# A change to a kernel

A Trainium2 kernel in raw Bass. Each change is traced through the code before it is run; then its result is given, and at the end why.

## The inputs

From the reference program:

~~~python
kernel_name = 'mk_conv_preact_d1_conv_nhwc256_78d74f'
_drawn_inputs = setup_inputs
def setup_inputs(seed: int = 0):
    np.random.seed(seed)
    _w = jnp.asarray
    def _rec_inputs():
        import jax
        import jax.numpy as jnp
        _gk = jax.random.key(seed)
        x = -0.0003929 + 0.9999 * jax.random.normal(jax.random.fold_in(_gk, 1), (1, 256, 256, 256), jnp.float32)
        return x
    x = _rec_inputs()
    def _L0_conv_setup():
        import jax, jax.numpy as jnp
        import numpy as np
        EPS = 1e-05
        def _to_heads(x, B, s, i, h, d):
            return jnp.transpose(x.reshape(B, s, i, h, d), (0, 2, 3, 1, 4))
        key = jax.random.key(seed)
        ks = jax.random.split(key, 8)
        B, s, i, c = (1, 256, 256, 256)
        h, d = (8, 32)
        m = jax.random.normal(ks[0], (B, s, i, c), dtype=jnp.float32)
        msa_mask = jnp.ones((B, s, i), dtype=jnp.float32)
        sc = 1.0 / np.sqrt(c)
        return {'m': m, 'msa_mask': msa_mask, 'ln_w': jnp.ones((c,), jnp.float32), 'ln_b': jnp.zeros((c,), jnp.float32), 'wq': jax.random.normal(ks[1], (h * d, c), jnp.float32) * sc, 'wk': jax.random.normal(ks[2], (h * d, c), jnp.float32) * sc, 'wv': jax.random.normal(ks[3], (h * d, c), jnp.float32) * sc, 'wg': jax.random.normal(ks[4], (h * d, c), jnp.float32) * sc, 'bg': jnp.zeros((h * d,), jnp.float32), 'wo': jax.random.normal(ks[5], (c, h * d), jnp.float32) * sc, 'bo': jnp.zeros((c,), jnp.float32)}
    _L0_conv_all = _L0_conv_setup()
    _L0_conv_in = {k: v for k, v in _L0_conv_all.items() if k in ('msa_mask', 'ln_w', 'ln_b', 'wq', 'wk', 'wv', 'wg', 'bg', 'wo', 'bo', )}
    del _L0_conv_all
    return {
        "x": x,
        "L0_conv_msa_mask": _L0_conv_in["msa_mask"],
        "L0_conv_ln_w": _L0_conv_in["ln_w"],
        "L0_conv_ln_b": _L0_conv_in["ln_b"],
        "L0_conv_wq": _L0_conv_in["wq"],
        "L0_conv_wk": _L0_conv_in["wk"],
        "L0_conv_wv": _L0_conv_in["wv"],
        "L0_conv_wg": _L0_conv_in["wg"],
        "L0_conv_bg": _L0_conv_in["bg"],
        "L0_conv_wo": _L0_conv_in["wo"],
        "L0_conv_bo": _L0_conv_in["bo"],
    }
def setup_inputs(seed=0):
    import zlib
    import numpy as np
    out = dict(_drawn_inputs(seed))
    spreads = {'L0_conv_ln_w': (1.0, 0.2),
     'L0_conv_ln_b': (0.0, 0.1),
     'L0_conv_bg': (0.0, 2.0),
     'L0_conv_bo': (0.0, 0.1)}
    factors = {}
    for name, (base, spread) in spreads.items():
        noise = np.random.default_rng([zlib.crc32(name.encode()), seed]).standard_normal(out[name].shape)
        drawn = base * np.exp(spread * noise) if base else spread * noise
        out[name] = jnp.asarray(drawn.astype(out[name].dtype))
    for name, factor in factors.items():
        out[name] = (out[name] * factor).astype(out[name].dtype)
    return out
~~~

## The kernel

This version passes the check below.

~~~python
import concourse.bass as bass
from concourse import mybir
import numpy as np
from contextlib import ExitStack
F32 = mybir.dt.float32
F32R = mybir.dt.float32r
F16 = mybir.dt.float16
BF16 = mybir.dt.bfloat16
ALU = mybir.AluOpType
ACT = mybir.ActivationFunctionType
X = mybir.AxisListType.X
P = 128
HEAD_DIM = 32
GROUPS = 32
GN_EPS = 1e-5
LN_EPS = 1e-5
MASKED = -1e9
TINY = 1e-30
STAT_TOKENS = 32
JOBS = [
    (0, "A", "zt", 0, 1), (0, "PV", "o", -1, 0), (0, "B", "v", 1, 0),
    (1, "A", "zt", 1, 1), (1, "PV", "o", 0, 0), (1, "B", "g", 0, 0),
    (2, "A", "ot", 1, -1), (2, "PV", "o", 1, 0), (2, "B", "g", 1, 0),
    (3, "A", "k", 0, 1), (3, "PV", "o", 2, 0), (3, "B", "q", 0, 1),
    (4, "A", "out", 1, -1), (4, "PV", "o", 3, 0),
    (5, "A", "ot", 0, 0), (5, "PV", "o", 4, 0), (5, "B", "q", 1, 1),
    (6, "A", "k", 1, 1), (6, "PV", "o", 5, 0), (6, "B", "v", 0, 1),
    (7, "A", "out", 0, 0), (7, "PV", "o", 6, 0),
]
PROLOGUE = [("zt", 0), ("zt", 1), ("q", 0), ("k", 0), ("q", 1), ("k", 1), ("v", 0)]
KINDS = ("zt", "q", "k", "v", "g", "o", "ot", "out")
PER_PAIR = {k: 8 if k == "o" else 2 for k in KINDS}
BANK = {(kind, number % 8 if kind == "o" else number): n % 2 for n, (_, _, kind, number, _) in enumerate(JOBS)}
def build_msa(nc, x, mask, ln_w, ln_b, wq, wk, wv, wg, bg, wo, bo, out):
    _, S, I, C = x.shape
    HD = wq.shape[0]
    NQ = S // P
    NC = C // P
    NM = HD // P
    NH = HD // HEAD_DIM
    PAIRS = I // 2
    CHUNKS = 8
    STAT_TILES = S * I // (P * STAT_TOKENS)
    GC = C // GROUPS
    MW = min(P, I)
    MT = I // MW
    assert (NQ, NC, NM, NH) == (2, 2, 2, 8) and PAIRS % 2 == 0 and PAIRS >= 4
    SCALE = float(HEAD_DIM) ** -0.5
    x_stat = x.rearrange("b (j r) i c -> (b j) (r i c)", j=STAT_TILES).rearrange("j (p n) -> j p n", p=P)
    x_cols = x.rearrange("b (q p) i c -> p (b q) i c", p=P)
    out_cols = out.rearrange("b (q p) i c -> p (b q) i c", p=P)
    ctx = ExitStack()
    with ctx:
        def sb(name, shape, dt=F32):
            return ctx.enter_context(nc.sbuf_tensor(name, shape, dt))
        def sem(name):
            return ctx.enter_context(nc.semaphore(name))
        ident = sb("ident", [P, P])
        mean_mat = sb("mean_mat", [P, P])
        minus_half = sb("minus_half", [P, 4])
        ln_eps = sb("ln_eps", [P, 4])
        half_col = sb("half_col", [P, 1])
        wait_carrier = sb("wait_carrier", [P, 1])
        lnw_row = sb("lnw_row", [P, C])
        lnb_row = sb("lnb_row", [P, C])
        bo_row = sb("bo_row", [P, C])
        bg_col = sb("bg_col", [P, NM])
        keep = sb("keep", [P, NQ, I])
        mask_bias = sb("mask_bias", [P, NQ, I])
        mask_bias_t = sb("mask_bias_t", [P, MT, S], BF16)
        column_hot = sb("column_hot", [P, MT * I], BF16)
        kept_min = sb("kept_min", [P, 1])
        kept_row = sb("kept_row", [1, P])
        masked_flag = sb("masked_flag", [1, 1], mybir.dt.int32)
        w_nat = {n: sb(f"w_nat_{n}", [P, NM, C]) for n in "qkvgo"}
        w_hi = {n: sb(f"w_hi_{n}", [P, NC, HD], F32R) for n in "qkvgo"}
        w_lo = {n: sb(f"w_lo_{n}", [P, NC, HD], F32R) for n in "qkvgo"}
        w_tmp = sb("w_tmp", [P, NM, C])
        bias = {n: sb(f"bias_{n}", [P, NM]) for n in "qkvg"}
        v_scale = sb("v_scale", [P, NM])
        v_rscale = sb("v_rscale", [P, NM])
        TILE = STAT_TOKENS * C
        xs_flat = sb("xs", [P, 2 * TILE])
        xs = xs_flat[:, :].rearrange("p (b n) -> p b n", b=2)
        gn_stats = sb("gn_stats", [P, GROUPS, STAT_TILES, 6])
        gn_part = sb("gn_part", [P, GROUPS, 2])
        gn_mean = sb("gn_mean", [P, GROUPS])
        gn_dev = sb("gn_dev", [P, GROUPS])
        gn_var = sb("gn_var", [P, GROUPS])
        gn_rstd = sb("gn_rstd", [P, GROUPS])
        gn_shift = sb("gn_shift", [P, GROUPS])
        gn_scale_row = sb("gn_scale_row", [P, C])
        gn_shift_row = sb("gn_shift_row", [P, C])
        placed = [0]
        def over_xs(*shape):
            n = int(np.prod(shape))
            placed[0] += n
            dims = {f"d{i}": d for i, d in enumerate(shape)}
            names = " ".join(dims)
            return xs_flat[:, placed[0] - n:placed[0]].rearrange(f"p ({names}) -> p {names}", **dims)
        xt = sb("xt", [P, 2, NQ, 2, C])
        xb = over_xs(2, NQ, 2, C)
        xn = sb("xn", [P, NQ * 2, C])
        z = over_xs(NQ, 2, C)
        row_stats = sb("row_stats", [P, NQ * 2, 6])
        row_mv = sb("row_mv", [P, NQ * 2, 2])
        row_rstd = sb("row_rstd", [P, NQ * 2])
        zt = [[sb(f"zt{part}{b}", [P, NC, 2 * S], F32R) for part in ("hi", "lo")] for b in range(2)]
        qt = [[sb(f"q{part}{b}", [P, NM, 2 * S], F32R) for part in ("hi", "lo")] for b in range(2)]
        kt = [[sb(f"k{part}{b}", [P, NM, 2 * S], F32R) for part in ("hi", "lo")] for b in range(2)]
        vt = [[sb(f"v{part}{b}", [P, 2, NQ, NH, HEAD_DIM + 1], F16) for part in ("hi", "lo")] for b in range(2)]
        gt = over_xs(2, NM, 2 * S)
        neg_max = sb("neg_max", [P, 2, 4])
        row_rsum = sb("row_rsum", [P, 4])
        probs = over_xs(2, 4, S)
        pt = [sb("pt_hi", [P, 2, 4, P], F16), sb("pt_lo", [P, 2, 4, P], F16)]
        o_rows = over_xs(2, NQ, HD)
        og = over_xs(NM, S)
        ogt = [sb("og_hi", [P, NM, S], F32R), sb("og_lo", [P, NM, S], F32R)]
        psum = ctx.enter_context(nc.psum_tensor("psum", [P, 8, 512], F32))
        logits = [psum[:, 2 * b:2 * b + 2, :] for b in range(2)]
        pt_psum = psum[:, 4:6, :]
        job_psum = [psum[:, 6, :], psum[:, 7, :]]
        s_const = sem("s_const")
        s_consts_loaded = sem("s_consts_loaded")
        s_weights_loaded = sem("s_weights_loaded")
        s_stat_x = [sem(f"s_stat_x{b}") for b in range(2)]
        s_stat_used = sem("s_stat_used")
        s_dve = sem("s_dve")
        s_pool = sem("s_pool")
        s_w_folded = sem("s_w_folded")
        s_w_transposed = sem("s_w_transposed")
        s_w_split = sem("s_w_split")
        s_gn_partial = sem("s_gn_partial")
        s_gn_summed = sem("s_gn_summed")
        s_gn_rows = sem("s_gn_rows")
        s_setup = sem("s_setup")
        s_gn_var = sem("s_gn_var")
        s_x = [sem(f"s_x{b}") for b in range(2)]
        s_stored = [sem(f"s_stored{b}") for b in range(2)]
        s_xb = sem("s_xb")
        s_affine = sem("s_affine")
        s_row_stats_own = sem("s_row_stats_own")
        s_row_stats = sem("s_row_stats")
        s_row_rstd = sem("s_row_rstd")
        s_z = sem("s_z")
        s_filled = {k: sem(f"s_{k}_filled") for k in KINDS}
        s_hi = {k: sem(f"s_{k}_hi") for k in ("zt", "q", "k", "v", "ot")}
        s_drained = {k: sem(f"s_{k}_drained") for k in KINDS}
        s_og_lo = sem("s_og_lo")
        s_gate = sem("s_gate")
        s_logits = sem("s_logits")
        s_max = sem("s_max")
        s_exp = sem("s_exp")
        s_pt = sem("s_pt")
        s_pt_hi = sem("s_pt_hi")
        s_pt_lo = sem("s_pt_lo")
        s_rsum = sem("s_rsum")
        block = ctx.enter_context(nc.Block())
        def bank_of(kind, number):
            return job_psum[BANK[kind, number]]
        def count(kind, number, pair):
            return pair * PER_PAIR[kind] + (number + 1)
        def over_pairs(eng, body):
            body(0, 0, 0, True, False)
            with eng.Fori(0, PAIRS // 2 - 1) as u:
                body(2 * u + 1, u, 1, False, False)
                body(2 * u + 2, u + 1, 0, False, False)
            body(PAIRS - 1, PAIRS // 2 - 1, 1, False, True)
        def jobs(slot, place, first, last):
            for s, pl, kind, number, dp in JOBS:
                if s == slot and pl == place and not (last and dp == 1):
                    if not (first and (dp == -1 or number == -1)):
                        yield kind, number, dp
        @block.sync
        def _(sp):
            for n, w in (("q", wq), ("k", wk), ("v", wv), ("g", wg), ("o", wo)):
                sp.dma_start(w_nat[n][:, :, :], w.rearrange("(m p) c -> p m c", p=P)).then_inc(s_weights_loaded, 16)
            sp.dma_start(lnw_row[:, :], ln_w.partition_broadcast(P)).then_inc(s_consts_loaded, 16)
            sp.dma_start(lnb_row[:, :], ln_b.partition_broadcast(P)).then_inc(s_consts_loaded, 16)
            sp.dma_start(bo_row[:, :], bo.partition_broadcast(P)).then_inc(s_consts_loaded, 16)
            sp.dma_start(bg_col[:, :], bg.rearrange("(m p) -> p m", p=P),
                         allow_slow_non_contiguous=True).then_inc(s_consts_loaded, 16)
            sp.dma_start(mask_bias[:, :, :], mask.rearrange("b (q p) i -> p (b q) i", p=P)).then_inc(s_consts_loaded, 16)
            for b in range(2):
                sp.dma_start(xs[:, b, :], x_stat[b]).then_inc(s_stat_x[b], 16)
            with (sp.Fori(1, STAT_TILES // 2) if STAT_TILES > 2 else ExitStack()) as j:
                for b in range(2 if STAT_TILES > 2 else 0):
                    sp.wait_ge(s_stat_used, 2 * j + (b - 1))
                    sp.dma_start(xs[:, b, :], x_stat[bass.ds(2 * j + b, 1)].rearrange("a p n -> (a p) n"))\
                      .then_inc(s_stat_x[b], 16)
            for b in range(2):
                sp.dma_start(xt[:, b], x_cols[:, :, 2 * b:2 * b + 2, :]).then_inc(s_x[b], 16)
            def body(pair, half, par, first, last):
                if not last:
                    if not (isinstance(pair, int) and pair + 2 >= PAIRS):
                        sp.wait_ge(s_xb, pair + 1)
                        sp.dma_start(xt[:, par], x_cols[:, :, bass.ds(2 * pair + 4, 2), :]).then_inc(s_x[par], 16)
                if not first:
                    sp.wait_ge(s_drained["out"], 2 * pair)
                    sp.dma_start(out_cols[:, :, bass.ds(2 * pair - 2, 2), :], xb[:, 1 - par])\
                      .then_inc(s_stored[1 - par], 16)
            body(0, 0, 0, True, False)
            with sp.Fori(0, PAIRS // 2 - 2) as u:
                body(2 * u + 1, u, 1, False, False)
                body(2 * u + 2, u + 1, 0, False, False)
            body(PAIRS - 3, PAIRS // 2 - 2, 1, False, False)
            body(PAIRS - 2, PAIRS // 2 - 1, 0, False, False)
            body(PAIRS - 1, PAIRS // 2 - 1, 1, False, True)
            sp.wait_ge(s_drained["out"], 2 * PAIRS)
            sp.dma_start(out_cols[:, :, 2 * PAIRS - 2:2 * PAIRS, :], xb[:, 1]).then_inc(s_stored[1], 16)
            sp.wait_ge(s_stored[0], 16 * (PAIRS // 2))
            sp.wait_ge(s_stored[1], 16 * (PAIRS // 2))
        @block.gpsimd
        def _(pool):
            chain = [0]
            def link(ins):
                chain[0] += 1
                ins.then_inc(s_pool, 1)
                pool.wait_ge(s_pool, chain[0])
            link(nc.gpsimd.memset(ident[:, :], 0.0))
            link(nc.gpsimd.affine_select(out=ident[:, :], in_=ident[:, :], compare_op=ALU.not_equal, fill=1.0,
                                         base=0, pattern=[[-1, P]], channel_multiplier=1))
            nc.gpsimd.memset(mean_mat[:, :], 1.0 / P)
            nc.gpsimd.memset(ln_eps[:, :], LN_EPS)
            nc.gpsimd.memset(half_col[:, :], 0.5)
            link(nc.gpsimd.memset(column_hot[:, :], 0.0))
            for a in range(MT):
                at = a * I + a * MW
                link(nc.gpsimd.affine_select(out=column_hot[:, at:at + MW], in_=column_hot[:, at:at + MW],
                                             compare_op=ALU.not_equal, fill=1.0, base=0, pattern=[[-1, MW]],
                                             channel_multiplier=1))
            for b in range(2):
                nc.gpsimd.memset(vt[b][0][:, :, :, :, HEAD_DIM:HEAD_DIM + 1], 1.0)
            nc.gpsimd.memset(minus_half[:, :], -0.5).then_inc(s_const, 1)
            pool.wait_ge(s_gn_var, 1)
            link(nc.gpsimd.tensor_scalar(gn_var[:, :], gn_var[:, :], GN_EPS, None, ALU.add))
            nc.gpsimd.tensor_tensor(gn_rstd[:, :], gn_var[:, :],
                                    minus_half[:, 0:1].to_broadcast([P, GROUPS]), ALU.pow).then_inc(s_setup, 1)
            pool.wait_ge(s_gn_rows, 1)
            def affine(pair, half, par):
                pool.wait_ge(s_x[par], 16 * (half + 1))
                if not (isinstance(pair, int) and pair == 0):
                    pool.wait_ge(s_z, 2 * pair)
                rows = gn_scale_row[:, :].unsqueeze(1).to_broadcast([P, NQ * 2, C])
                shift = gn_shift_row[:, :].unsqueeze(1).to_broadcast([P, NQ * 2, C])
                src = xt[:, par].rearrange("p q i c -> p (q i) c")
                nc.gpsimd.tensor_tensor(xn[:, :, :], src, rows, ALU.mult).then_inc(s_affine, 1)
                pool.wait_ge(s_affine, 2 * pair + 1)
                nc.gpsimd.tensor_tensor(xn[:, :, :], xn[:, :, :], shift, ALU.add).then_inc(s_affine, 1)
            def make_z(pair):
                pool.wait_ge(s_row_stats, pair + 1)
                nc.gpsimd.tensor_tensor(row_rstd[:, :], row_mv[:, :, 1], ln_eps[:, :], ALU.add).then_inc(s_row_rstd, 1)
                pool.wait_ge(s_row_rstd, 2 * pair + 1)
                nc.gpsimd.tensor_tensor(row_rstd[:, :], row_rstd[:, :], minus_half[:, :], ALU.pow)\
                         .then_inc(s_row_rstd, 1)
                pool.wait_ge(s_row_rstd, 2 * pair + 2)
                if not (isinstance(pair, int) and pair == 0):
                    pool.wait_ge(s_filled["zt"], 2 * pair)
                rows = [P, NQ * 2, C]
                z_rows = z.rearrange("p q i c -> p (q i) c")
                nc.gpsimd.tensor_tensor(z_rows, xn[:, :, :], row_mv[:, :, 0:1].to_broadcast(rows), ALU.subtract)\
                         .then_inc(s_z, 1)
                pool.wait_ge(s_z, 2 * pair + 1)
                nc.gpsimd.tensor_tensor(z_rows, z_rows, row_rstd[:, :].unsqueeze(2).to_broadcast(rows), ALU.mult)\
                         .then_inc(s_z, 1)
            def add_bo(pair, half, par):
                if not (isinstance(pair, int) and pair < 2):
                    pool.wait_ge(s_stored[par], 16 * half)
                bo_rows = bo_row[:, :].unsqueeze(1).to_broadcast([P, NQ * 2, C])
                nc.gpsimd.tensor_tensor(xb[:, par].rearrange("p q i c -> p (q i) c"),
                                        xt[:, par].rearrange("p q i c -> p (q i) c"), bo_rows, ALU.add)\
                         .then_inc(s_xb, 1)
            def og_lo(number, pair):
                pool.wait_ge(s_hi["ot"], count("ot", number, pair))
                nc.gpsimd.tensor_tensor(ogt[1][:, :, :], og[:, :, :], ogt[0][:, :, :].bitcast(F32), ALU.subtract)\
                         .then_inc(s_og_lo, 1)
            def gate(number, pair, par):
                pool.wait_ge(s_drained["g"], count("g", number, pair))
                nc.gpsimd.tensor_tensor(gt[:, par, number, :], gt[:, par, number, :],
                                        half_col[:, 0:1].to_broadcast([P, 2 * S]), ALU.mult).then_inc(s_gate, 1)
                pool.wait_ge(s_gate, 4 * pair + 2 * number + 1)
                nc.gpsimd.tensor_tensor(gt[:, par, number, :], gt[:, par, number, :],
                                        half_col[:, 0:1].to_broadcast([P, 2 * S]), ALU.add).then_inc(s_gate, 1)
            affine(0, 0, 0)
            make_z(0)
            affine(1, 0, 1)
            make_z(1)
            add_bo(0, 0, 0)
            def body(pair, half, par, first, last):
                gate(0, pair, par)
                gate(1, pair, par)
                if not first:
                    og_lo(1, pair - 1)
                if not last and not (isinstance(pair, int) and pair + 2 >= PAIRS):
                    affine(pair + 2, half + 1, par)
                    make_z(pair + 2)
                og_lo(0, pair)
                if not last:
                    add_bo(pair + 1, half if par == 0 else half + 1, 1 - par)
            body(0, 0, 0, True, False)
            with pool.Fori(0, PAIRS // 2 - 2) as u:
                body(2 * u + 1, u, 1, False, False)
                body(2 * u + 2, u + 1, 0, False, False)
            body(PAIRS - 3, PAIRS // 2 - 2, 1, False, False)
            body(PAIRS - 2, PAIRS // 2 - 1, 0, False, False)
            body(PAIRS - 1, PAIRS // 2 - 1, 1, False, True)
            og_lo(1, PAIRS - 1)
        @block.scalar
        def _(act):
            def drain_hi(kind, number, dp, pair, par):
                psb = bank_of(kind, number)
                if kind == "o" or kind == "out":
                    return
                act.wait_ge(s_filled[kind] if kind != "ot" else s_drained["ot"], count(kind, number, pair))
                if kind == "zt":
                    nc.scalar.activation(zt[par][0][:, number, :], psb, ACT.Copy).then_inc(s_hi["zt"], 1)
                elif kind in "qk":
                    dst = (qt if kind == "q" else kt)[par][0]
                    nc.scalar.activation(dst[:, number, :], psb, ACT.Identity, bias=bias[kind][:, number:number + 1])\
                             .then_inc(s_hi[kind], 1)
                elif kind == "v":
                    nc.scalar.activation(vt[par][0][:, number, :, :, 0:HEAD_DIM],
                                         psb.rearrange("p (t h d) -> p t h d", t=NQ, h=NH), ACT.Copy)\
                             .then_inc(s_hi["v"], 1)
                elif kind == "g":
                    nc.scalar.activation(gt[:, par, number, :], psb, ACT.Tanh, bias=bias["g"][:, number:number + 1],
                                         scale=0.5).then_inc(s_drained["g"], 1)
                elif kind == "ot":
                    nc.scalar.activation(ogt[0][:, :, :], og[:, :, :], ACT.Copy).then_inc(s_hi["ot"], 1)
            def exps(chunk, c):
                act.wait_ge(s_max, chunk + 1)
                for n in range(4):
                    e = nc.scalar.activation(probs[:, c % 2, n, :], logits[c % 2][:, n // 2, (n % 2) * S:(n % 2 + 1) * S],
                                             ACT.Exp, bias=neg_max[:, c % 2, n:n + 1])
                e.then_inc(s_exp, 1)
            act.wait_ge(s_setup, 4)
            for kind, number in PROLOGUE:
                drain_hi(kind, number, 0, 0, 0)
            exps(0, 0)
            def body(pair, half, par, first, last):
                for c in range(CHUNKS):
                    chunk = CHUNKS * pair + c
                    for kind, number, dp in jobs(c, "A", first, last):
                        if kind != "ot":
                            drain_hi(kind, number, dp, pair + dp, (par + dp) % 2)
                    act.wait_ge(s_pt, chunk + 1)
                    nc.scalar.activation(pt[0][:, :, :, :].rearrange("p h n k -> p h (n k)"), pt_psum, ACT.Copy)\
                             .then_inc(s_pt_hi, 1)
                    for kind, number, dp in jobs(c, "A", first, last):
                        if kind == "ot":
                            drain_hi(kind, number, dp, pair + dp, (par + dp) % 2)
                    for kind, number, dp in jobs(c, "B", first, last):
                        drain_hi(kind, number, dp, pair + dp, (par + dp) % 2)
                    if not (last and c == CHUNKS - 1):
                        exps(chunk + 1, (c + 1) % CHUNKS)
            over_pairs(act, body)
            drain_hi("ot", 1, 0, PAIRS - 1, 1)
        @block.vector
        def _(dve):
            chain = [0]
            def link(ins):
                chain[0] += 1
                ins.then_inc(s_dve, 1)
                dve.wait_ge(s_dve, chain[0])
            dve.wait_ge(s_consts_loaded, 16 * 5)
            dve.wait_ge(s_weights_loaded, 16 * 5)
            lnw = lnw_row[:, :].unsqueeze(1).to_broadcast([P, NM, C])
            lnb = lnb_row[:, :].unsqueeze(1).to_broadcast([P, NM, C])
            for n in "qkvg":
                link(nc.vector.tensor_tensor(w_tmp[:, :, :], w_nat[n][:, :, :], lnb, ALU.mult))
                nc.vector.tensor_reduce(bias[n][:, :], w_tmp[:, :, :], X, ALU.add)
                link(nc.vector.tensor_tensor(w_nat[n][:, :, :], w_nat[n][:, :, :], lnw, ALU.mult))
            link(nc.vector.tensor_scalar(w_nat["q"][:, :, :], w_nat["q"][:, :, :], SCALE, None, ALU.mult))
            link(nc.vector.tensor_scalar(bias["q"][:, :], bias["q"][:, :], SCALE, None, ALU.mult))
            link(nc.vector.tensor_tensor(bias["g"][:, :], bias["g"][:, :], bg_col[:, :], ALU.add))
            link(nc.vector.tensor_scalar(bias["g"][:, :], bias["g"][:, :], 0.5, None, ALU.mult))
            link(nc.vector.tensor_reduce(v_scale[:, :], w_nat["v"][:, :, :], X, ALU.max, apply_absolute_value=True))
            link(nc.vector.tensor_scalar(v_scale[:, :], v_scale[:, :], TINY, None, ALU.max))
            link(nc.vector.reciprocal(v_rscale[:, :], v_scale[:, :]))
            link(nc.vector.tensor_tensor(bias["v"][:, :], bias["v"][:, :], v_rscale[:, :], ALU.mult))
            for m in range(NM):
                link(nc.vector.tensor_scalar(w_nat["v"][:, m, :], w_nat["v"][:, m, :], v_rscale[:, m:m + 1], None, ALU.mult))
            link(nc.vector.tensor_scalar(keep[:, :, :], mask_bias[:, :, :], 0.0, None, ALU.is_gt))
            link(nc.vector.tensor_reduce(kept_min[:, :], keep[:, :, :].rearrange("p q i -> p (q i)"), X, ALU.min))
            nc.vector.tensor_scalar(mask_bias[:, :, :], keep[:, :, :], -MASKED, MASKED, ALU.mult, ALU.add).then_inc(s_w_folded, 1)
            for n, name in enumerate("qkvgo"):
                dve.wait_ge(s_w_transposed, n + 1)
                ps = psum[:, n, :].rearrange("p (k n) -> p k n", k=NC)
                if name == "o":
                    for k in range(NC):
                        link(nc.vector.tensor_scalar(w_tmp[:, k, :], ps[:, k, :], v_scale[:, k:k + 1], None, ALU.mult))
                else:
                    link(nc.vector.tensor_copy(w_tmp[:, :, :], ps))
                link(nc.vector.tensor_copy(w_hi[name][:, :, :], w_tmp[:, :, :]))
                link(nc.vector.tensor_tensor(w_lo[name][:, :, :], w_tmp[:, :, :], w_hi[name][:, :, :].bitcast(F32), ALU.subtract))
            dve.wait_ge(s_w_transposed, 6)
            nc.vector.tensor_copy(mask_bias_t[0:MW, :, :], psum[0:MW, 5, 0:MT * S].rearrange("p (a s) -> p a s", a=MT)).then_inc(s_setup, 1)
            dve.wait_ge(s_w_transposed, 7)
            link(nc.vector.tensor_reduce(kept_row[0:1, 0:1], psum[0:1, 6, 0:P], X, ALU.min))
            nc.vector.tensor_scalar(masked_flag[0:1, 0:1], kept_row[0:1, 0:1], -1.0, 1.0, ALU.mult, ALU.add)\
                     .then_inc(s_setup, 1)
            def stat_tile(b, j, h):
                dve.wait_ge(s_stat_x[b], 16 * (h + 1))
                for g in range(GROUPS):
                    src = xs[:, b, :].rearrange("p (n c) -> p n c", c=C)[:, :, g * GC:(g + 1) * GC]
                    dst = gn_stats[:, g, bass.ds(j, 1), :].rearrange("p a s -> p (a s)")
                    last = nc.vector.bn_stats(dst, src)
                last.then_inc(s_stat_used, 1)
            with dve.Fori(0, STAT_TILES // 2) as h:
                stat_tile(0, 2 * h, h)
                stat_tile(1, 2 * h + 1, h)
            dve.wait_ge(s_stat_used, STAT_TILES)
            for g in range(GROUPS):
                last = nc.vector.bn_aggr(gn_part[:, g, :], gn_stats[:, g, :, :].rearrange("p j s -> p (j s)"))
            last.then_inc(s_gn_partial, 1)
            dve.wait_ge(s_gn_summed, 1)
            link(nc.vector.tensor_copy(gn_mean[:, :], psum[:, 6, 0:GROUPS]))
            link(nc.vector.tensor_tensor(gn_dev[:, :], gn_part[:, :, 0], gn_mean[:, :], ALU.subtract))
            link(nc.vector.tensor_tensor(gn_dev[:, :], gn_dev[:, :], gn_dev[:, :], ALU.mult))
            nc.vector.tensor_tensor(gn_dev[:, :], gn_dev[:, :], gn_part[:, :, 1], ALU.add).then_inc(s_gn_partial, 1)
            dve.wait_ge(s_gn_summed, 2)
            nc.vector.tensor_copy(gn_var[:, :], psum[:, 7, 0:GROUPS]).then_inc(s_gn_var, 1)
            dve.wait_ge(s_setup, 3)
            link(nc.vector.tensor_tensor(gn_shift[:, :], gn_mean[:, :], gn_rstd[:, :], ALU.mult))
            link(nc.vector.tensor_scalar(gn_shift[:, :], gn_shift[:, :], -1.0, None, ALU.mult))
            link(nc.vector.tensor_copy(gn_scale_row[:, :].rearrange("p (g c) -> p g c", c=GC),
                                       gn_rstd[:, :].unsqueeze(2).to_broadcast([P, GROUPS, GC])))
            link(nc.vector.tensor_copy(gn_shift_row[:, :].rearrange("p (g c) -> p g c", c=GC),
                                       gn_shift[:, :].unsqueeze(2).to_broadcast([P, GROUPS, GC])))
            nc.vector.memset(row_rstd[:, 0:1], 0.0).then_inc(s_gn_rows, 1)
            nc.vector.memset(row_mv[:, 0, 0:1], 0.0).then_inc(s_setup, 1)
            def row_statistics(pair):
                dve.wait_ge(s_affine, 2 * pair + 2)
                for r in range(NQ * 2):
                    last = nc.vector.bn_stats(row_stats[:, r, :], xn[:, r, :])
                last.then_inc(s_row_stats_own, 1)
            def row_aggregate(pair):
                dve.wait_ge(s_row_stats_own, pair + 1)
                nc.vector.memset(wait_carrier[:, :], 0.0)
                for r in range(NQ * 2):
                    last = nc.vector.bn_aggr(row_mv[:, r, :], row_stats[:, r, :])
                last.then_inc(s_row_stats, 1)
            def maxes(chunk, c):
                dve.wait_ge(s_logits, chunk + 1)
                nc.vector.tensor_reduce(neg_max[:, c % 2, :], logits[c % 2].rearrange("p h (q k) -> p (h q) k", q=NQ),
                                        X, ALU.max, negate=True).then_inc(s_max, 1)
            def drain(kind, number, pair, par):
                psb = bank_of(kind, number)
                if kind in ("zt", "q", "k", "v"):
                    dve.wait_ge(s_hi[kind], count(kind, number, pair))
                if kind == "zt":
                    hi, lo = zt[par]
                    nc.vector.tensor_tensor(lo[:, number, :], psb, hi[:, number, :].bitcast(F32), ALU.subtract)\
                             .then_inc(s_drained["zt"], 1)
                elif kind in ("q", "k"):
                    hi, lo = (qt if kind == "q" else kt)[par]
                    nc.vector.scalar_tensor_tensor(lo[:, number, :], psb, bias[kind][:, number:number + 1],
                                                   hi[:, number, :].bitcast(F32), ALU.add, ALU.subtract)\
                             .then_inc(s_drained[kind], 1)
                elif kind == "v":
                    hi, lo = vt[par]
                    nc.vector.tensor_tensor(lo[:, number, :, :, 0:HEAD_DIM],
                                            psb.rearrange("p (t h d) -> p t h d", t=NQ, h=NH),
                                            hi[:, number, :, :, 0:HEAD_DIM], ALU.subtract)\
                             .then_inc(s_drained["v"], 1)
                elif kind == "ot":
                    dve.wait_ge(s_filled["ot"], count("ot", number, pair))
                    dve.wait_ge(s_gate, 4 * pair + 4)
                    for m in range(NM):
                        last = nc.vector.scalar_tensor_tensor(og[:, m, :], psb[:, m * S:(m + 1) * S], bias["v"][:, m:m + 1],
                                                              gt[:, par, m, number * S:(number + 1) * S],
                                                              ALU.add, ALU.mult)
                    last.then_inc(s_drained["ot"], 1)
                elif kind == "out":
                    dve.wait_ge(s_filled["out"], count("out", number, pair))
                    dve.wait_ge(s_xb, pair + 1)
                    for q in range(NQ):
                        dst = xb[:, par, q, number, :]
                        mask_col = keep[:, q, bass.ds(2 * pair + number, 1)]
                        last = nc.vector.scalar_tensor_tensor(dst, psb[:, q * C:(q + 1) * C], mask_col, dst,
                                                              ALU.mult, ALU.add)
                    last.then_inc(s_drained["out"], 1)
            def normalise(chunk, c):
                dve.wait_ge(s_filled["o"], chunk + 1)
                column, hp = c // 4, c % 4
                o = bank_of("o", c)[:, 0:4 * (HEAD_DIM + 1)].rearrange("p (h q d) -> p h q d", h=2, q=NQ)
                nc.vector.reciprocal(row_rsum[:, :].rearrange("p (h q) -> p h q", h=2), o[:, :, :, HEAD_DIM])\
                         .then_inc(s_rsum, 1)
                dve.wait_ge(s_rsum, chunk + 1)
                by = row_rsum[:, :].rearrange("p (h q) -> p h q", h=2).unsqueeze(3).to_broadcast([P, 2, NQ, HEAD_DIM])
                dst = o_rows[:, column, :, 2 * hp * HEAD_DIM:2 * (hp + 1) * HEAD_DIM].rearrange("p q (h d) -> p h q d", h=2)
                nc.vector.tensor_tensor(dst, o[:, :, :, 0:HEAD_DIM], by, ALU.mult).then_inc(s_drained["o"], 1)
            for pair in range(2):
                row_statistics(pair)
                row_aggregate(pair)
            for kind, number in PROLOGUE:
                drain(kind, number, 0, 0)
            maxes(0, 0)
            def body(pair, half, par, first, last):
                for c in range(CHUNKS):
                    chunk = CHUNKS * pair + c
                    if not (last and c == CHUNKS - 1):
                        maxes(chunk + 1, (c + 1) % CHUNKS)
                    for kind, number, dp in jobs(c, "A", first, last):
                        drain(kind, number, pair + dp, (par + dp) % 2)
                    if not (first and c == 0):
                        normalise(chunk - 1, (c - 1) % CHUNKS)
                    dve.wait_ge(s_pt_hi, chunk + 1)
                    nc.vector.tensor_tensor(pt[1][:, :, :, :].rearrange("p h n k -> p h (n k)"), pt_psum,
                                            pt[0][:, :, :, :].rearrange("p h n k -> p h (n k)"), ALU.subtract)\
                             .then_inc(s_pt_lo, 1)
                    if not last and not (isinstance(pair, int) and pair + 2 >= PAIRS):
                        if c == 4:
                            row_statistics(pair + 2)
                        if c == 5:
                            row_aggregate(pair + 2)
                    for kind, number, dp in jobs(c, "B", first, last):
                        drain(kind, number, pair + dp, (par + dp) % 2)
            body(0, 0, 0, True, False)
            with dve.Fori(0, PAIRS // 2 - 2) as u:
                body(2 * u + 1, u, 1, False, False)
                body(2 * u + 2, u + 1, 0, False, False)
            body(PAIRS - 3, PAIRS // 2 - 2, 1, False, False)
            body(PAIRS - 2, PAIRS // 2 - 1, 0, False, False)
            body(PAIRS - 1, PAIRS // 2 - 1, 1, False, True)
            normalise(CHUNKS * PAIRS - 1, CHUNKS - 1)
            drain("ot", 1, PAIRS - 1, 1)
            drain("out", 1, PAIRS - 1, 1)
        @block.tensor
        def _(pe):
            pe.wait_ge(s_const, 1)
            pe.wait_ge(s_w_folded, 1)
            for n, name in enumerate("qkvgo"):
                for k in range(NC):
                    for m in range(NM):
                        last = nc.tensor.transpose(psum[:, n, k * HD + m * P:k * HD + (m + 1) * P],
                                                   w_nat[name][:, m, k * P:(k + 1) * P], ident[:, :])
                last.then_inc(s_w_transposed, 1)
            for a in range(MT):
                for q in range(NQ):
                    last = nc.tensor.transpose(psum[0:MW, 5, a * S + q * P:a * S + (q + 1) * P],
                                               mask_bias[:, q, a * MW:(a + 1) * MW], ident[:, :])
            last.then_inc(s_w_transposed, 1)
            nc.tensor.transpose(psum[0:1, 6, 0:P], kept_min[:, 0:1], ident[:, :]).then_inc(s_w_transposed, 1)
            pe.wait_ge(s_gn_partial, 1)
            nc.tensor.matmul(psum[:, 6, 0:GROUPS], mean_mat[:, :], gn_part[:, :, 0], start=True, stop=True)\
                     .then_inc(s_gn_summed, 1)
            pe.wait_ge(s_gn_partial, 2)
            nc.tensor.matmul(psum[:, 7, 0:GROUPS], mean_mat[:, :], gn_dev[:, :], start=True, stop=True)\
                     .then_inc(s_gn_summed, 1)
            PASSES = ((0, 0), (0, 1), (1, 0))
            use_mask = [False]
            held = {}
            def run_job(kind, number, dp, pair, par):
                bank = BANK[kind, number]
                if bank in held:
                    k0, n0, d0 = held[bank]
                    pe.wait_ge(s_drained[k0], count(k0, n0, pair + d0))
                held[bank] = (kind, number, dp)
                ps = job_psum[bank]
                at = pair + dp
                if kind == "zt":
                    pe.wait_ge(s_z, 2 * at + 2)
                    for i in range(2):
                        for q in range(NQ):
                            last = nc.tensor.transpose(ps[:, i * S + q * P:i * S + (q + 1) * P],
                                                       z[:, q, i, number * P:(number + 1) * P], ident[:, :])
                elif kind in ("q", "k", "g"):
                    pe.wait_ge(s_drained["zt"], 2 * at + 2)
                    n = 0
                    for c in range(NC):
                        for a, b in PASSES:
                            w = (w_hi, w_lo)[a][kind]
                            last = nc.tensor.matmul(ps, w[:, c, number * P:(number + 1) * P], zt[par][b][:, c, :],
                                                    start=(n == 0), stop=(n == 5))
                            n += 1
                elif kind == "v":
                    for q in range(NQ):
                        n = 0
                        for c in range(NC):
                            for a, b in PASSES:
                                w = (w_hi, w_lo)[b]["v"]
                                lhs = zt[par][a][:, c, number * S + q * P:number * S + (q + 1) * P]
                                last = nc.tensor.matmul(ps[:, q * HD:(q + 1) * HD], lhs, w[:, c, :],
                                                        start=(n == 0), stop=(n == 5))
                                n += 1
                elif kind == "ot":
                    pe.wait_ge(s_drained["o"], 8 * at + 4 * (number + 1))
                    for m in range(NM):
                        for q in range(NQ):
                            last = nc.tensor.transpose(ps[:, m * S + q * P:m * S + (q + 1) * P],
                                                       o_rows[:, number, q, m * P:(m + 1) * P], ident[:, :])
                elif kind == "out":
                    pe.wait_ge(s_og_lo, count("ot", number, at))
                    for q in range(NQ):
                        n = 0
                        for m in range(NM):
                            for a, b in PASSES:
                                w = (w_hi, w_lo)[b]["o"]
                                last = nc.tensor.matmul(ps[:, q * C:(q + 1) * C], ogt[a][:, m, q * P:(q + 1) * P],
                                                        w[:, m, :], start=(n == 0), stop=(n == 5))
                                n += 1
                last.then_inc(s_filled[kind], 1)
            def run_logits(chunk, c, pair, par):
                if not (isinstance(chunk, int) and chunk < 2):
                    pe.wait_ge(s_exp, chunk - 1)
                pe.wait_ge(s_drained["q"], 2 * pair + (c % 4) // 2 + 1)
                pe.wait_ge(s_drained["k"], 2 * pair + (c % 4) // 2 + 1)
                column, hp = c // 4, c % 4
                m = hp // 2
                masked = use_mask[0]
                if masked:
                    for h in range(2):
                        for a in range(MT):
                            hot = column_hot[0:MW, bass.ds(a * I + 2 * pair + column, 1)].to_broadcast([MW, P])
                            src = mask_bias_t[0:MW, a:a + 1, :].to_broadcast([MW, NQ, S])
                            nc.tensor.matmul(logits[c % 2][:, h, :].rearrange("p (q k) -> p q k", q=NQ), hot, src,
                                             start=(a == 0), stop=False, skip_group_check=True)
                for q in range(NQ):
                    for n, (a, b) in enumerate(PASSES):
                        for h in range(2):
                            rows = slice((2 * hp + h) % 4 * HEAD_DIM, ((2 * hp + h) % 4 + 1) * HEAD_DIM)
                            last = nc.tensor.matmul(logits[c % 2][:, h, q * S:(q + 1) * S],
                                                    qt[par][a][rows, m, column * S + q * P:column * S + (q + 1) * P],
                                                    kt[par][b][rows, m, column * S:(column + 1) * S],
                                                    start=(n == 0 and not masked), stop=(n == 2), skip_group_check=True)
                last.then_inc(s_logits, 1)
            def run_weighted_sum(chunk, c, par, pair, dp):
                bank = BANK["o", c]
                k0, n0, d0 = held[bank]
                pe.wait_ge(s_drained[k0], count(k0, n0, pair + d0))
                held[bank] = ("o", c, dp)
                pe.wait_ge(s_pt_lo, chunk + 1)
                pe.wait_ge(s_drained["v"], 2 * (pair + dp) + c // 4 + 1)
                column, hp = c // 4, c % 4
                for h in range(2):
                    for q in range(NQ):
                        n = 0
                        for k in range(NQ):
                            for a, b in PASSES:
                                o = (h * NQ + q) * (HEAD_DIM + 1)
                                w = HEAD_DIM + (b == 0)
                                last = nc.tensor.matmul(job_psum[bank][:, o:o + w], pt[a][:, h, k * NQ + q, :],
                                                        vt[par][b][:, column, k, 2 * hp + h, 0:w],
                                                        start=(n == 0), stop=(n == 5))
                                n += 1
                last.then_inc(s_filled["o"], 1)
            def run_transposes(chunk, c):
                pe.wait_ge(s_exp, chunk + 1)
                if not (isinstance(chunk, int) and chunk < 1):
                    pe.wait_ge(s_pt_lo, chunk)
                for h in range(2):
                    for k in range(NQ):
                        for q in range(NQ):
                            n = k * NQ + q
                            last = nc.tensor.transpose(pt_psum[:, h, n * P:(n + 1) * P],
                                                       probs[:, c % 2, h * NQ + q, k * P:(k + 1) * P], ident[:, :])
                last.then_inc(s_pt, 1)
            def body(pair, half, par, first, last):
                for c in range(CHUNKS):
                    chunk = CHUNKS * pair + c
                    if c < CHUNKS - 1:
                        run_logits(chunk + 1, c + 1, pair, par)
                    elif not last:
                        run_logits(chunk + 1, 0, pair + 1, 1 - par)
                    for kind, number, dp in jobs(c, "A", first, last):
                        run_job(kind, number, dp, pair, (par + dp) % 2)
                    if c > 0:
                        run_weighted_sum(chunk - 1, c - 1, par, pair, 0)
                    elif not first:
                        run_weighted_sum(chunk - 1, CHUNKS - 1, 1 - par, pair, -1)
                    run_transposes(chunk, c)
                    for kind, number, dp in jobs(c, "B", first, last):
                        run_job(kind, number, dp, pair, (par + dp) % 2)
                for b, (k0, n0, d0) in list(held.items()):
                    held[b] = (k0, n0, d0 - 1)
            def attention():
                held.clear()
                for kind, number in PROLOGUE:
                    run_job(kind, number, 0, 0, 0)
                run_logits(0, 0, 0, 0)
                over_pairs(pe, body)
                run_weighted_sum(CHUNKS * PAIRS - 1, CHUNKS - 1, 1, PAIRS, -1)
                run_job("ot", 1, -1, PAIRS, 1)
                run_job("out", 1, -1, PAIRS, 1)
            pe.wait_ge(s_setup, 4)
            masked_rows = pe.value_load(masked_flag[0:1, 0:1], min_val=0, max_val=1)
            with pe.If(masked_rows > 0):
                use_mask[0] = True
                attention()
            with pe.Else():
                use_mask[0] = False
                attention()
_INS = ["x", "L0_conv_msa_mask", "L0_conv_ln_w", "L0_conv_ln_b", "L0_conv_wq", "L0_conv_wk", "L0_conv_wv",
        "L0_conv_wg", "L0_conv_bg", "L0_conv_wo", "L0_conv_bo"]
def kernel(**inputs):
    import numpy as _np
    import concourse.bacc as _bacc
    from concourse import mybir as _mybir
    from concourse.bass_utils import run_bass_kernel_spmd as _run
    nc = _bacc.Bacc("TRN2", target_bir_lowering=False, num_devices=1)
    arrays, args = {}, []
    for name in _INS:
        a = _np.ascontiguousarray(inputs[name])
        arrays[f"in_{name}_dram"] = a
        args.append(nc.dram_tensor(f"in_{name}_dram", a.shape, _mybir.dt.from_np(a.dtype), kind="ExternalInput").ap())
    shape = arrays["in_x_dram"].shape
    args.append(nc.dram_tensor("out_0_dram", shape, _mybir.dt.float32, kind="ExternalOutput").ap())
    build_msa(nc, *args)
    r = _run(nc, [arrays], core_ids=[0])
    return r.results[0]["out_0_dram"]
~~~

## The check

Each version is built for the chip and then run in the instruction-level simulator with its race detector on. The run must end, and the outputs must be finite and agree with the reference within bounds. A version can fail by a data race, a semaphore race, a deadlock, NaN or inf, wrong values, a read of memory that it has not written, or a refusal by the build. The simulator fills memory that was never written with NaN and refuses most reads of bytes that still belong to an earlier tile.

## Change 1, to the kernel above

~~~diff
--- before.py
+++ after.py
@@ -430,13 +430,13 @@
                                        gn_shift[:, :].unsqueeze(2).to_broadcast([P, GROUPS, GC])))
             nc.vector.memset(row_rstd[:, 0:1], 0.0).then_inc(s_gn_rows, 1)
             nc.vector.memset(row_mv[:, 0, 0:1], 0.0).then_inc(s_setup, 1)
-            def row_statistics(pair):
+            def row_statistics(pair, part):
                 dve.wait_ge(s_affine, 2 * pair + 2)
-                for r in range(NQ * 2):
+                for r in range(NQ * part, NQ * (part + 1)):
                     last = nc.vector.bn_stats(row_stats[:, r, :], xn[:, r, :])
                 last.then_inc(s_row_stats_own, 1)
             def row_aggregate(pair):
-                dve.wait_ge(s_row_stats_own, pair + 1)
+                dve.wait_ge(s_row_stats_own, 2 * pair + 2)
                 nc.vector.memset(wait_carrier[:, :], 0.0)
                 for r in range(NQ * 2):
                     last = nc.vector.bn_aggr(row_mv[:, r, :], row_stats[:, r, :])
@@ -492,7 +492,8 @@
                 dst = o_rows[:, column, :, 2 * hp * HEAD_DIM:2 * (hp + 1) * HEAD_DIM].rearrange("p q (h d) -> p h q d", h=2)
                 nc.vector.tensor_tensor(dst, o[:, :, :, 0:HEAD_DIM], by, ALU.mult).then_inc(s_drained["o"], 1)
             for pair in range(2):
-                row_statistics(pair)
+                row_statistics(pair, 0)
+                row_statistics(pair, 1)
                 row_aggregate(pair)
             for kind, number in PROLOGUE:
                 drain(kind, number, 0, 0)
@@ -512,8 +513,10 @@
                              .then_inc(s_pt_lo, 1)
                     if not last and not (isinstance(pair, int) and pair + 2 >= PAIRS):
                         if c == 4:
-                            row_statistics(pair + 2)
-                        if c == 5:
+                            row_statistics(pair + 2, 0)
+                        if c == 6:
+                            row_statistics(pair + 2, 1)
+                        if c == 6:
                             row_aggregate(pair + 2)
                     for kind, number, dp in jobs(c, "B", first, last):
                         drain(kind, number, pair + dp, (par + dp) % 2)
~~~

### Trace

1. The hunks, in order.
   - `row_statistics(pair, part)` now covers rows `range(NQ * part, NQ * (part + 1))` of `xn` and `row_stats`, and increments `s_row_stats_own` once per part.
   - `row_aggregate` now waits for `2 * pair + 2` instead of `pair + 1`.
   - The vector prologue calls part 0, part 1, then the aggregate, for pairs 0 and 1.
   - In the main body, part 0 runs at c == 4, and part 1 and the aggregate run at c == 6. The aggregate was at c == 5.
   - No shape, PSUM bank or allocation changes.

2. Row coverage. NQ = 2, so part 0 gives r = 0, 1 and part 1 gives r = 2, 3. `xn` and `row_stats` both have NQ * 2 = 4 rows. `row_aggregate` reads r = 0..3. All four rows are written for every pair, none twice, and `last` is bound in each call because the range holds two rows.

3. Semaphore values. `s_row_stats_own` is incremented only in `row_statistics` and waited on only in `row_aggregate`.
   - Prologue: pair 0 raises it to 1, 2, and the wait is for 2. Pair 1 raises it to 3, 4, and the wait is for 4.
   - Body(0): part 0 for pair 2 gives 5, part 1 gives 6, and the wait is 2*2+2 = 6.
   - Loop trip u, odd body: pair = 2u+1, argument 2u+3, wait 4u+8. For u = 0 the total is 8 after pair 3. It agrees.
   - Even body at u = 30: pair = 62, argument 64, total 2*65 = 130, wait 130.
   - PAIRS = 128. The literal body(125) handles argument 127, with total 256 and wait 256. Bodies 126 and 127 are skipped for all three calls by the same guard.
   
   Could another set of increments meet the wait? The target is the sum of every increment issued so far, all from one strictly FIFO engine, so it is met only when both parts are finished. There is no ambiguity here.

4. Same-engine read-after-write at c == 6. Part 1's `bn_stats` writes rows 2, 3 and `bn_aggr` reads them directly afterwards. The Trainium skill's VectorE page says the DRAIN does not make a same-engine read-after-write safe and that a semaphore does. `dve.wait_ge(s_row_stats_own, 2 * pair + 2)` stands between them. The increment sits on r = 3, the last of its part; r = 2 precedes it on a FIFO engine, and the `wait_carrier` memset also lies before the first `bn_aggr`. Rows 0, 1 were counted by part 0's own increment.

5. Is `xn` stable from c == 4 to c == 6, now that half of it is read later? The writers of `xn` are the two `affine` operations on Pool. After `affine(pair+2)`, Pool enters `make_z(pair+2)`, whose first line is `pool.wait_ge(s_row_stats, pair + 1)` with its own argument, so it waits for pair + 3. That increment comes from the last `bn_aggr` of the aggregate, which follows both parts. The next `affine` comes after that and also waits for `s_z`. Hence neither part can meet a new write of `xn`. Both parts also wait for `s_affine >= 2*(pair+2)+2`, which is the second, adding operation.

6. Reuse of `row_stats` and `row_mv`. Part 0 for pair p writes `row_stats` rows 0, 1 that aggregate p-1 read. Part 0 waits for `s_affine` 2p+2. `affine(p)` runs after `make_z(p-1)`, which waited for `s_row_stats` p, the end of that aggregate. The order is carried by semaphores. `row_mv` is read by `make_z(p-1)`, and `affine(p)` waits `s_z` 2p before it starts, so aggregate p overwrites it only afterwards. `row_rstd` is Pool's alone once the earlier memset has been done.

7. Does the later aggregate close a cycle? Pool's body order is gate, gate, `og_lo(1, pair-1)`, `affine(pair+2)`, `make_z(pair+2)`, `og_lo(0, pair)`, `add_bo(pair+1)`. With the aggregate at c == 6, `og_lo(0, pair)` cannot run before Vector passes that point. Who needs `s_og_lo` = 2*pair+1? The PE job `(7, "A", "out", 0, 0)` does, in slot 7. The question is whether Vector needs anything from PE slot 7 before its c == 6 aggregate.
   - `maxes(chunk+1)` at c = 6 needs logits of chunk 7, which PE issues at the head of slot 6.
   - `drain("k", 1)` needs `s_hi["k"]`, from the Scalar slot 6 A drain, fed by PE slot 6 A.
   - `normalise` of chunk 5 needs the slot 6 weighted sum.
   - `s_pt_hi` for chunk 6 needs the slot 6 transposes and the Scalar copy.
   
   All of these precede PE slot 7.

8. PE slot 6 itself must get through. By the JOBS index, k1 (n = 17) uses bank 1 and waits for o4 (n = 15), drained by Vector at c = 5. o5 (n = 18) uses bank 0 and waits for q1, drained at c = 5 B. v0 (n = 19) uses bank 1 and waits for k1, drained at c = 6 A before the statistics. None needs `s_og_lo`, and neither does `run_logits` in slot 7: it wants `s_exp`, q and k. So Vector reaches the aggregate, Pool finishes `make_z` and `og_lo(0)`, and PE's out job proceeds. Vector waits for `s_filled["out"]` only at c = 7. One slot later would have closed a cycle, since that drain stands before c == 7's statistics; c == 6 stays on the safe side.

9. Other inputs to Pool at this point. `make_z(pair+2)` waits `s_filled["zt"]` = 2*(pair+2), which are the zt jobs for pair+1 in slots 0 and 1, already past. `affine(pair+2)` wants `s_x`, and the sync engine's load for pair+2 waits `s_xb` pair+1, given by `add_bo(pair)` in the previous body. Scalar's slot 5 `ot` drain needs `s_drained["ot"]`, which Vector issues at c = 5 from `s_gate` 4*pair+4; the gates come first in Pool's body. None depends on the aggregate.

10. Consumers of the delayed results. PE zt for pair+2 runs in slot 0 of the next body and waits `s_z` 2*(pair+2)+2. `add_bo(pair+1)` is needed by the out drain at slot 7 of the next body, through `s_xb`. In the last such body, pair 125, the same waits hold. `og` is overwritten by the ot 1 drain in slot 2 of the next body, after Vector's out 0 drain, whose `s_filled["out"]` implies `s_og_lo`. Only delay remains, with no missing order.

11. The prologue: part 0 and part 1 for pair 0 wait `s_affine` 2, then the aggregate releases `make_z(0)`; pair 1 waits for 4. Pool's order `affine(0)`, `make_z(0)`, `affine(1)`, `make_z(1)` matches.

12. Weighing. No fault was found. The riskiest new access is part 1's late read of `xn` together with the aggregate at c == 6. It is closed against overwriting by `pool.wait_ge(s_row_stats, pair + 1)`, and against a cycle by the `out` 0 job waiting only in slot 7. The arithmetic is unchanged, so the forecast is that the version passes.

Verdict before the run: it passes the check (chance of passing: 95 in 100).

### Result

The version passed the check.

## Why change 1 passed

A near version deadlocked:

~~~text
DeadlockException: Deadlock detected!
simulate(): machine quiescent with 36 timeline(s) still parked — deadlock:
  core 0 I-1552: parked on SemWait { wait: SyncWait { sync_type: semaphore, id: 133, ant_name: Some("s_out_filled"), wait_mode: sem_ge_imm, wait_value: Some(1), wait_reg: None }, receive_overhead_ns: 11 }
  core 0 I-226: parked on SemWait { wait: SyncWait { sync_type: semaphore, id: 123, ant_name: Some("s_row_stats"), wait_mode: sem_ge_imm, wait_value: Some(3), wait_reg: None }, receive_overhead_ns: 35 }
[cut]
~~~

From that version to this one:

~~~diff
--- before.py
+++ after.py
@@ -517,5 +517,5 @@
                         if c == 6:
                             row_statistics(pair + 2, 1)
-                        if c == 7:
+                        if c == 6:
                             row_aggregate(pair + 2)
                     for kind, number, dp in jobs(c, "B", first, last):
~~~

The place that could break is a cycle among Vector, Pool and PE. Pool runs `make_z(pair + 2)` before `og_lo(0, pair)`, and `make_z` opens with `pool.wait_ge(s_row_stats, pair + 1)`. PE's `(7, "A", "out", 0, 0)` waits for `s_og_lo`, and Vector's slot 7 `drain` waits for `s_filled["out"]`. The aggregate must therefore stand before that drain in Vector's order. `if c == 6:` in front of `row_aggregate(pair + 2)` does this, and nothing Vector needs up to that point comes from PE after slot 6.

The near version had `if c == 7:`. In pair 0 Vector would stop in `drain("out", 0, ...)` at count 1, ahead of the aggregate. The message shows I-1552 parked on `s_out_filled` at 1 and I-226 on `s_row_stats` at 3, which is `make_z(2)`'s value. PE's wait for `s_og_lo` at 1 is the likely middle link; its line is not among those printed.

The split itself is counted: two increments per pair meet `2 * pair + 2`, 256 for pair 127. That wait also orders `bn_stats` before `bn_aggr` on the same engine, for which the Trainium skill's VectorE page asks a semaphore. The deciding rule, that each engine meets its waits in program order and none may need a later instruction of its own, comes from the code and the message.

On a chip. No chip run of this version is shown, and a pass in the simulator leaves that open.

The trace in hindsight. The forecast was right. Steps 7 and 8 decided it: they placed PE's `out` 0 job in slot 7, showed that Vector needs nothing from there before the c == 6 aggregate, and said that one slot later closes a cycle, which the near version's run confirms. Recounted: waits 2, 4, 6, 8, 130 and 256, and the banks and predecessors of jobs 17, 18 and 19, all agree. One sentence of step 8 is too wide: Vector waits for `s_filled["out"]` at c == 7 for `out` 0 of its own pair, but also at c == 4 for `out` 1 of the pair before, from `(4, "A", "out", 1, -1)`. That earlier wait needs only `og_lo(1, pair - 1)`, which Pool issues ahead of `affine(pair + 2)` and `make_z(pair + 2)`, so the conclusion stands. No step rested on left-out lines. The pass settles for the simulator the late read of `xn` and the reuse of `row_stats` and `row_mv`.

To carry over. When a producer step is moved later in one engine's slot loop, find which in-order engine waits for it, what that engine issues afterwards, and the first slot in which the moved step's own engine waits for that result; the step must stay ahead of that wait.
